# A change to a kernel

A Trainium2 kernel in Tile. Each change is traced through the code before it is run; then its result is given, and at the end why.

## The inputs

From the reference program:

~~~python
kernel_name = 'mk_adj_resnorm_d4_adj_512_239d31'
~~~

The reference program's inputs, by name, type and shape:

~~~text
x: float32 [3327, 512]
adj: int32 [3327, 3327]
L0_gnn_W: float32 [8, 512, 64]
L0_gnn_a1: float32 [8, 64]
L0_gnn_a2: float32 [8, 64]
L1_gnn_W_self: float32 [512, 512]
L1_gnn_b_self: float32 [512]
L1_gnn_W_nb: float32 [512, 512]
L1_gnn_b_nb: float32 [512]
L1_gnn_W_comb: float32 [1024, 512]
L1_gnn_b_comb: float32 [512]
L2_gnn_W_nb: float32 [512, 512]
L2_gnn_b_nb: float32 [512]
L2_gnn_W_line: float32 [512, 512]
L2_gnn_b_line: float32 [512]
L3_gnn_W: float32 [4, 128, 128]
L3_gnn_a: float32 [4, 256]
~~~

## The kernel

This version passes the check below. Parts that the changes do not touch are left out, as marked.

~~~python
from contextlib import ExitStack
import concourse.bass as bass
import concourse.tile as tile
from concourse import mybir
from concourse.masks import make_identity
from concourse._compat import with_exitstack
F32 = mybir.dt.float32
BF16 = mybir.dt.bfloat16
FP8 = mybir.dt.float8e4
F32R = mybir.dt.float32r
I32 = mybir.dt.int32
I8 = mybir.dt.int8
# ... lines 13 to 18 left out
PSUM = bass.MemoryType.PSUM
DRAM = bass.MemoryType.DRAM
P = 128
# ... lines 22 to 27 left out
def general_path(
    ctx: ExitStack,
# ... lines 30 to 48 left out
):
    nc = tc.nc
    N, D = x.shape
    NB = (N + P - 1) // P
# ... lines 53 to 57 left out
    const = ctx.enter_context(tc.tile_pool(name="const", bufs=1))
    dram = ctx.enter_context(tc.tile_pool(name="dram", bufs=1, space=DRAM))
# ... lines 60 to 88 left out
    def load_block(t, src, b):
        if src is not x:
# ... lines 91 to 104 left out
    def layernorm_store(fin, y, b, dst):
# ... lines 106 to 109 left out
        rs = fin.tile([P, 1], F32, name="rs")
        nc.gpsimd.tensor_scalar(rs, mv[:, 1:2], EPS, 1.0, ALU.add, ALU.mult)
        nc.gpsimd.tensor_tensor(rs, rs, mhalf, ALU.pow)
        o = fin.tile([P, D], F32, name="o")
        nc.vector.tensor_scalar(o, y, mv[:, 0:1], rs, ALU.subtract, ALU.mult)
        if dst is not out:
# ... lines 116 to 127 left out
    def gat(lname, src, dst, H, OUT, load_weights, first):
        FUSED = OUT < P
        M = OUT + 1 if FUSED else OUT
        HM = H * M
        with ExitStack() as lay:
            keep = lay.enter_context(tc.tile_pool(name=lname + "keep", bufs=1))
# ... lines 134 to 144 left out
            with tc.tile_pool(name=lname + "pw", bufs=1) as wp, \
                    tc.tile_pool(name=lname + "px", bufs=3) as xp, \
                    tc.tile_pool(name=lname + "pp", bufs=2, space=PSUM) as ps:
# ... lines 148 to 154 left out
                for b in range(NB):
                    xb = xp.tile([P, D], F32, name="xb")
                    load_block(xb, src, b)
                    pt = ps.tile([P, DC, P], F32, name="pt")
                    for c in range(DC):
                        nc.tensor.transpose(pt[:, c, :], xb[:, c * P:(c + 1) * P], ident)
# ... lines 161 to 179 left out
            with ExitStack() as pa:
                one = pa.enter_context(tc.tile_pool(name=lname + "a1", bufs=1))
                two = pa.enter_context(tc.tile_pool(name=lname + "a2", bufs=2))
                ps = pa.enter_context(tc.tile_pool(name=lname + "ap", bufs=4, space=PSUM))
# ... lines 184 to 217 left out
            with tc.tile_pool(name=lname + "s", bufs=2) as sp, \
                    tc.tile_pool(name=lname + "sp", bufs=2, space=PSUM) as ps:
# ... lines 220 to 233 left out
            with ExitStack() as pm:
                one = pm.enter_context(tc.tile_pool(name=lname + "m1", bufs=1))
                two = pm.enter_context(tc.tile_pool(name=lname + "m2", bufs=2))
                tp = pm.enter_context(tc.tile_pool(name=lname + "mt", bufs=4))
                fin = pm.enter_context(tc.tile_pool(name=lname + "mf", bufs=2))
# ... lines 239 to 244 left out
                with tc.tile_pool(name=lname + "cp", bufs=1, space=PSUM) as ps:
# ... lines 246 to 252 left out
                ps = pm.enter_context(tc.tile_pool(name=lname + "mp", bufs=2, space=PSUM))
                G = 512 // M
                for b0, nb in chunks(7):
# ... lines 256 to 267 left out
                        acc = ps.tile([P, 2, 512], F32, name="acc")
# ... lines 269 to 312 left out
                    for q in range(nb):
                        xb = fin.tile([P, D], F32, name="xb")
                        load_block(xb, src, b0 + q)
                        hq = hb[:, q].rearrange("p h o -> p (h o)")
                        e = fin.tile([P, D], F32, name="e")
                        nc.vector.tensor_scalar(e, hq, 0.0, None, ALU.min)
                        nc.scalar.activation(e, e, AF.Exp)
                        nc.vector.tensor_scalar(hq, hq, 0.0, None, ALU.max)
                        nc.vector.scalar_tensor_tensor(e, e, -1.0, hq, ALU.add, ALU.add)
                        nc.vector.tensor_add(e, e, xb)
                        layernorm_store(fin, e, b0 + q, dst)
    def aggregate(lname, src, dst, edge, rrow, load_weights, dense):
        with ExitStack() as lay:
            one = lay.enter_context(tc.tile_pool(name=lname + "1", bufs=1))
            two = lay.enter_context(tc.tile_pool(name=lname + "2", bufs=2))
            three = lay.enter_context(tc.tile_pool(name=lname + "3", bufs=3))
            fin = lay.enter_context(tc.tile_pool(name=lname + "f", bufs=2))
            pa = lay.enter_context(tc.tile_pool(name=lname + "pa", bufs=1, space=PSUM))
            ps = lay.enter_context(tc.tile_pool(name=lname + "ps", bufs=2, space=PSUM))
# ... lines 332 to 341 left out
                acc = pa.tile([P, DC, 512], F32, name="acc")
# ... lines 343 to 349 left out
                at = two.tile([P, DC, 4 * P], F32, name="at")
# ... lines 351 to 369 left out
    def l0_weights(wp, xp):
        H, _, OUT = l0_w.shape
# ... lines 372 to 395 left out
    def l1_dense(one, fin, ps, weights, b0, nb, at, xt, xr, dst):
# ... lines 397 to 406 left out
        for q in range(nb):
            po = ps.tile([P, D], F32, name="po")
            for c in range(2 * DC):
                nc.tensor.matmul(po, comb[:, c, q * P:(q + 1) * P], wc[:, c, :],
                                 start=c == 0, stop=c == 2 * DC - 1)
            y = fin.tile([P, D], F32, name="e")
            nc.vector.tensor_add(y, po, bc)
# ... lines 414 to 426 left out
    def l2_dense(one, fin, ps, weights, b0, nb, at, xt, xr, dst):
        wn, wl, bn, bl = weights
        for q in range(nb):
            z = []
            for name, w, bias, v in (("xj", wn, bn, at), ("xi", wl, bl, xt)):
                po = ps.tile([P, D], F32, name="po")
                for c in range(DC):
                    nc.tensor.matmul(po, v[:, c, q * P:(q + 1) * P], w[:, c, :],
                                     start=c == 0, stop=c == DC - 1)
                zz = fin.tile([P, D], F32, name=name)
                nc.vector.tensor_add(zz, po, bias)
# ... lines 438 to 480 left out
LATE0 = 16
EARLY = 4
FIRST = 1
# ... lines 484 to 487 left out
class EdgeList:
    def __init__(self, pool, name, cuts, room, near, far, K, at):
        self.cuts, self.room, self.near, self.far, self.K, self.at = cuts, room, near, far, K, at
        L = self.L = -(-room // P)
        self.up, self.down = -(-near // P), (room - far) // P
# ... lines 493 to 496 left out
class Banks:
    def __init__(self, rest, **pools):
        self.rest, self.pools, self.shared = rest, pools, {}
    def tile(self, *args, **kw):
        tag = kw.pop("tag", kw["name"])
        tag = self.shared.get(tag, tag)
        return self.pools.get(tag, self.rest).tile(*args, tag=tag, **kw)
class Ring:
    def __init__(self, width, *tiles):
        self.parts = [t[:, :t.shape[1] // width * width].rearrange("p (n w) -> p n w", w=width) for t in tiles]
        self.part, self.at, self.live = 0, 0, []
# ... lines 508 to 510 left out
    def take(self, g):
        while self.at + g > self.parts[self.part].shape[1]:
            self.part, self.at = (self.part + 1) % len(self.parts), 0
        part, at = self.part, self.at
# ... lines 515 to 520 left out
class Sums(list):
    turn = 0
class Stages:
    def __init__(self, newest=False):
        self.live, self.newest = [], newest
    def add(self, stages):
        self.live.append(stages)
    def step(self):
        for stages in self.live[::-1] if self.newest else list(self.live):
            if next(stages, self) is self:
                self.live.remove(stages)
    def drain(self, between=lambda: None):
        while self.live:
# ... lines 534 to 536 left out
def sparse_path(ctx, tc, flag_i, x, adj, l0_w, l0_a1, l0_a2, l1_w_self, l1_b_self, l1_w_nb, l1_b_nb,
                l1_w_comb, l1_b_comb, l2_w_nb, l2_b_nb, l2_w_line, l2_b_line, l3_w, l3_a, out):
    nc = tc.nc
    N, D = x.shape
    NB = (N + P - 1) // P
# ... lines 542 to 548 left out
    def pool_in(lay, name, bufs=1, **kw):
        return lay.enter_context(tc.tile_pool(name=name, bufs=bufs, reuse_waits="tile", **kw))
    const = pool_in(ctx, "s_const")
    dram = ctx.enter_context(tc.tile_pool(name="s_dram", bufs=1, space=DRAM))
    keep = pool_in(ctx, "s_keep")
    order = [*range(1, FIRST + 1), 0, *range(FIRST + 1, NB)]
    lists = []
    for b in range(NB):
        lists.append([])
        if b:
# ... lines 559 to 562 left out
            for l in lists[b]:
                if l.up < l.L:
                    nc.gpsimd.memset(l.idx[:, l.up:], 0)
# ... lines 566 to 568 left out
    chunks_of = [sum(l.up for l in ls) for ls in lists]
    chunks_all = [sum(l.L for l in ls) for ls in lists]
    def mixed():
        left, ahead = list(range(1, NB - 1)), 0
        mean = sum(chunks_of[1:]) / (NB - 1)
        while left:
# ... lines 575 to 578 left out
    weave = list(mixed())
# ... lines 580 to 606 left out
    slot = iota("slot", KMAX, I16, 1, 0, 0)
# ... lines 608 to 615 left out
    before = const.tile([P, P], BF16, name="before")
# ... lines 617 to 637 left out
    H0, _, OUT0 = l0_w.shape
    H3, _, OUT3 = l3_w.shape
    ROWS = N + 3
    t0_d = dram.tile([ROWS, H0 * (OUT0 + 2)], F32, name="t0_d")
# ... lines 642 to 656 left out
    def transposed(pool, ps, src, xsum=None, b=0):
# ... lines 658 to 661 left out
        if xsum is None:
# ... lines 663 to 672 left out
    def times(ps, xt, w):
        po = ps.tile([P, D], F32, name="po")
        for c in range(DC):
            nc.tensor.matmul(po, xt[:, c, :], w[:, c], start=c == 0, stop=c == DC - 1)
        return po
# ... lines 678 to 695 left out
    def newton(fin, mv, r0):
        rs = fin.tile([P, 1], F32, name="rs")
        nc.vector.scalar_tensor_tensor(rs, mv[:, 1:2], EPS, r0, ALU.add, ALU.mult)
        nc.vector.scalar_tensor_tensor(rs, rs, -0.5, r0, ALU.mult, ALU.mult)
        nc.vector.scalar_tensor_tensor(rs, rs, 1.5, r0, ALU.add, ALU.mult)
        return rs
    def pieces(t3, t, src=None):
        src = t if src is None else src
# ... lines 704 to 710 left out
    def scaled(o, y, mv, rs):
        nc.vector.tensor_scalar(o, y, mv[:, 0:1], rs, ALU.subtract, ALU.mult)
    def scaled_by_act(o, y, nm, rs):
        nc.vector.tensor_mul(nm[:, 0:1], nm[:, 0:1], rs)
        nc.scalar.activation(o, y, AF.Identity, bias=nm[:, 0:1], scale=rs)
    def structure(big, mid, ps, m0):
# ... lines 717 to 738 left out
        ms = masks(order[0], fetch(order[0]))
        yield None
        for k, b in enumerate(order):
            ab = fetch(order[k + 1]) if k + 1 < NB else None
            if b == 0:
                nc.vector.tensor_add(deg[:, 0:1], half[:, 0, 0:1], half[:, 1, 0:1])
                ms = masks(order[k + 1], ab)
# ... lines 746 to 753 left out
            for l in lists[b]:
# ... lines 755 to 760 left out
                for s in range(n):
                    nc.vector.max(out=cand[:, s, :], in_=val[:, cuts[s]:cuts[s + 1]])
                    if s == n // 2:
                        if ab is not None:
                            ms = masks(order[k + 1], ab)
# ... lines 766 to 774 left out
                some = mid.tile([P, K], F32, name="some")
# ... lines 776 to 798 left out
                spans = [[(0, c0, min(G, l.up - c0))] for c0 in range(0, l.up, G)]
# ... lines 800 to 846 left out
    def groups(ring, blocks=range(NB), whole=False, first=()):
        for b in blocks:
            at = 0
            for l in lists[b]:
                c0, end = 0, l.L if whole else l.up
                while c0 < end:
# ... lines 853 to 869 left out
    def kept(sall, b, at, g):
        if sall is None or b == 0:
# ... lines 872 to 875 left out
    def select(pool, which, c0, g, dtype=F32, s=None):
        kw = {} if s is None else dict(saturate=False)
        s = pool.tile([P, GROUP, P], dtype, name="sel") if s is None else s
# ... lines 879 to 881 left out
    class Gat:
        def __init__(self, name, table, H, OUT, w, k):
# ... lines 884 to 889 left out
            self.written, self.later, self.space = 0, [], None
            self.turn, self.pinned, self.held = 0, False, [0, 0]
        def products(self, ps, xt):
            pw = []
            for s in range(2):
                pw.append(ps.tile([P, self.w.shape[3]], F32, name="po"))
# ... lines 896 to 898 left out
        def write(self, b, pool, pw, lift=None):
            H, OUT = self.H, self.OUT
            hh = H // 2
            tb = pool.tile([P, H, self.M], F32, name="tg", **({} if self.k == 0 else dict(bufs=1)))
            for s in range(2):
# ... lines 904 to 907 left out
                if lift is not None:
# ... lines 909 to 1014 left out
        def open_first(self, pool, ps, pacc):
# ... lines 1016 to 1044 left out
            self.acc = [pacc.tile([P, hh, OUT + 1], F32, name=f"acc0{s}") for s in range(2)]
# ... lines 1046 to 1048 left out
        def spaces(self):
            if self.space is None:
                return self.spare.pop(0), None
            t, n = self.space(), self.H * (self.OUT + 1)
# ... lines 1053 to 1062 left out
        def first_block(self, b, pool, ul, G, wt):
# ... lines 1064 to 1069 left out
            wt = pool.tile([P, H, P], F32, name="wt") if wt is None else wt
# ... lines 1071 to 1076 left out
            if self.space is None:
# ... lines 1078 to 1099 left out
        def group(self, item, pools, accs, done, sall=None):
            b, l, c0, g, at = item
            ring, sp, pacc, pone = pools
            H, OUT, M = self.H, self.OUT, self.M
# ... lines 1104 to 1111 left out
            na = min(g, max(0, l.up - c0))
# ... lines 1113 to 1119 left out
            for t, k, q0, q1 in parts:
                if q0 < q1:
                    o = t[:, q0 * P:q1 * P] if t is far else t[:, :(q1 - q0) * P]
# ... lines 1123 to 1127 left out
            for t, k, q0, q1 in parts:
                o, dk = ds[:, q0 * P:q1 * P], dgs[:, l.at, k:k + 1]
                if t is not far:
# ... lines 1131 to 1134 left out
            pg = pone.tile([P, 512], F32, name="pg")
            n = 1 if self.k else 3
            pe = pg[:, :GROUP * n * 2 * H].rearrange("p (c k h) -> p c h k", c=GROUP, k=n)
            w = pg[:, GROUP * n * 2 * H:GROUP * (2 * n + 1) * H].rearrange("p (c h) -> p c h", c=GROUP)
            for c in range(g):
                po = pg[:, c * n * 2 * H:(c + 1) * n * 2 * H]
                if n == 3:
                    nc.tensor.matmul(po, ds[:, c * P:(c + 1) * P],
                                     self.own[:, :, :, b].rearrange("p k h -> p (k h)"), start=True, stop=True)
                    continue
                for k in range(3):
                    nc.tensor.matmul(po, ds[:, c * P:(c + 1) * P], self.own[:, k, :, b],
                                     start=k == 0, stop=k == 2)
            S = sp.tile([P, GROUP, P], F32, name="sel")
            if have is None:
                turned = pg[:, 256:].bitcast(BF16)
# ... lines 1151 to 1163 left out
            if have is None:
# ... lines 1165 to 1172 left out
            while self.held[self.turn] if at == 0 else b not in accs:
                yield
            if at == 0:
                accs[b] = self.sums(pacc, self.turn)
                self.turn ^= not self.pinned
            for c in range(g):
                m = l.places(c0 + c, whole)
                last = at + c == total - 1
                if last and not whole:
                    while b not in self.factors:
# ... lines 1183 to 1193 left out
        def open_column(self, pool):
            H, OUT, M = self.H, self.OUT, self.M
# ... lines 1196 to 1211 left out
        def column(self, b, pool):
            H = self.H
            up = pool.tile([P, H, P], F32, name="upc", bufs=3)
            nc.sync.dma_start(up.rearrange("p h i -> p (h i)"),
# ... lines 1216 to 1218 left out
            for h in range(H):
                nc.vector.scalar_tensor_tensor(up[:, h, :], up[:, h, :], self.least[:, h:h + 1], col0[:, b, :],
                                               ALU.max, ALU.mult)
            self.factors[b] = up
# ... lines 1223 to 1225 left out
            acc = Sums(pacc.tile([P, 512], F32, name="acc", tag=f"acc{turn}")[:, :hh * self.M]
                       .rearrange("p (h m) -> p h m", h=hh) for s in range(2))
            acc.turn = turn
            return acc
        def open_dense(self, pool, ps, pacc, *spaces):
            H, OUT, M = self.H, self.OUT, self.M
            hh = H // 2
            self.pinned, self.turn = True, 0
            self.up, *self.wt = [t.rearrange("p (h i) -> p h i", i=P) for t in spaces[:3]]
# ... lines 1235 to 1240 left out
            for s in range(2):
                pf = ps.tile([P, hh * P], F32, name="pf", tag="po")
                nc.tensor.matmul(pf, ones, self.wt[0][:, s * hh:(s + 1) * hh], start=True, stop=True)
                nc.scalar.activation(self.up[:, s * hh:(s + 1) * hh], pf.rearrange("p (h i) -> p h i", i=P),
                                     AF.Exp, scale=1.0 - GAT_ALPHA)
                yield
            while self.held[1]:
                yield
            self.nil = pool.tile([1, OUT + 1], F32, name="nil")
            nc.vector.memset(self.nil, 0.0)
            self.acc = [pacc.tile([P, hh * P], F32, name="acct", tag="acc1") for s in range(2)]
            for s in range(2):
                nc.tensor.matmul(self.acc[s][:OUT + 1], self.nil, self.up[0:1, s * hh:(s + 1) * hh],
                                 start=True, stop=False)
            self.opened = True
        def dense(self, j, pool, ps, pacc, done):
            H, OUT, M = self.H, self.OUT, self.M
            hh = H // 2
            assert self.opened
            m = LAST if j == NB - 1 else P
            gd, wt = self.gd[j % 3], self.wt[j % 2]
            for p0, p1 in rows_of(j):
                nc.sync.dma_start(gd[p0:p1], self.table[2 + j * P + p0:2 + j * P + p1, :])
            yield
            g = gd.rearrange("p (h m) -> p h m", m=M)
            fs = pool.tile([P, 2, H], F32, name="fs", bufs=2)
            nc.vector.tensor_sub(fs[:m, 0], g[:m, :, OUT], self.cmax[:m])
            nc.scalar.activation(fs[:m, 1], fs[:m, 0], AF.Exp, scale=GAT_ALPHA - 1.0)
            nc.scalar.activation(g[:m, :, OUT], fs[:m, 0], AF.Exp)
            yield
            for h in range(H):
                nc.scalar.activation(g[:m, h, :OUT], g[:m, h, :OUT], AF.Identity, scale=g[:m, h, OUT:OUT + 1])
            nc.vector.tensor_tensor(wt[:m], self.up[:m], fs[:m, 1, :, None].to_broadcast([m, H, P]), ALU.max)
            nc.vector.tensor_mul(wt[:m], wt[:m], row0[:m, j, None, :].to_broadcast([m, H, P]))
            yield
            def out(h):
                return self.acc[h // hh][:OUT + 1, h % hh * P:(h % hh + 1) * P]
            for h in range(H):
                nc.tensor.matmul(out(h), g[:m, h, :OUT + 1], wt[:m, h, :], start=False, stop=False)
            if j < NB - 1:
                return
            yield
            g = self.gd[0].rearrange("p (h m) -> p h m", m=M)[0:1]
            nc.sync.dma_start(self.gd[0][0:1], self.table[0:1, :])
            nl = pool.tile([P, 1], F32, name="nl")
            nc.vector.tensor_scalar(nl, deg[:, 0:1], 0.0, None, ALU.is_equal)
            pl = ps.tile([P, 512], F32, name="pl", tag="tr")
            nc.tensor.matmul(pl[0:1, :P], nl, ident, start=True, stop=True)
            lone = pool.tile([1, P], F32, name="lone")
            nc.scalar.copy(lone, pl[0:1, :P])
            nc.vector.tensor_scalar(g[:, :, OUT], g[:, :, OUT], 0.0, 1.0, ALU.mult, ALU.add)
            yield
            for h in range(H):
                nc.tensor.matmul(out(h), g[:, h, :OUT + 1], lone, start=False, stop=False)
            for s in range(2):
                nc.tensor.matmul(self.acc[s][:OUT + 1], self.nil, self.up[0:1, s * hh:(s + 1) * hh],
                                 start=False, stop=True)
            turned = self.wt[0].rearrange("p (s h) i -> p s (h i)", s=2)[:OUT + 1]
            for s in range(2):
                nc.scalar.copy(turned[:, s], self.acc[s][:OUT + 1])
            yield
            acc = self.sums(pacc, 1)
            for h in range(H):
                nc.tensor.transpose(acc[h // hh][:, h % hh, :OUT + 1],
                                    turned[:, h // hh, h % hh * P:(h % hh + 1) * P], ident[:OUT + 1, :OUT + 1])
            self.pinned = False
            done(0, acc)
        def divided(self, fin, acc, h):
            H, OUT = self.H, self.OUT
            hh = H // 2
            h = h.rearrange("p (s h o) -> p s h o", s=2, h=hh)
            rden = fin.tile([P, 2, hh, 1], F32, name="rden")
            for s in range(2):
                nc.vector.tensor_scalar(rden[:, s], acc[s][:, :, OUT:OUT + 1], 1e-30, None, ALU.max)
            nc.vector.reciprocal(rden, rden)
            for s in range(2):
                for k in range(hh):
                    nc.scalar.activation(h[:, s, k], acc[s][:, k, :OUT], AF.Identity, scale=rden[:, s, k])
        def summed(self, fin, acc, xb):
            hq = acc
            if isinstance(acc, list):
                hq = fin.tile([P, D], F32, name="h")
                self.divided(fin, acc, hq)
                self.held[acc.turn] = 0
            e = fin.tile([P, D], F32, name="e")
            nc.scalar.activation(e, hq, AF.Exp)
            yield
            nc.vector.scalar_tensor_tensor(hq, hq, 0.0, xb, ALU.max, ALU.add)
            nm = fin.tile([P, 2], F32, name="nm")
            nc.vector.scalar_tensor_tensor(e, e, 1.0, hq, ALU.min, ALU.add, accum_out=nm[:, 0:1])
            nc.vector.tensor_scalar(nm[:, 0:1], nm[:, 0:1], -1.0 / D, None, ALU.mult)
            nc.scalar.activation(hq, e, AF.Square, bias=nm[:, 0:1], accum_out=nm[:, 1:2])
            if self.k == 0:
                for _ in range(AHEAD):
                    yield
                rs = fin.tile([P, 1], F32, name="rs")
                nc.gpsimd.tensor_scalar(rs, nm[:, 1:2], 1.0 / D, EPS, ALU.mult, ALU.add)
                nc.gpsimd.tensor_tensor(rs, rs, mhalf, ALU.pow)
                yield
            else:
                r0 = fin.tile([P, 1], F32, name="r0")
                nc.scalar.activation(r0, nm[:, 1:2], AF.Ln, bias=eps, scale=1.0 / D)
                nc.scalar.activation(r0, r0, AF.Exp, scale=-0.5)
                yield
                rs = fin.tile([P, 1], F32, name="rs")
                nc.vector.scalar_tensor_tensor(rs, nm[:, 1:2], EPS * D, r0, ALU.add, ALU.mult)
                nc.vector.scalar_tensor_tensor(rs, rs, -0.5 / D, r0, ALU.mult, ALU.mult)
                nc.vector.scalar_tensor_tensor(rs, rs, 1.5, r0, ALU.add, ALU.mult)
            return e, nm, rs
    def by_heads(w, c, H):
        return w[:, c].rearrange("p s (h m) -> p s h m", h=H // 2)[:, :, :, 1:1 + D // H]
    def score_weights(w, tmp, a, H, OUT):
        hh = H // 2
        for c in range(DC):
            for k in range(2):
                pr = tmp.tile([P, 2, hh, OUT], F32, name="pr")
                nc.vector.tensor_mul(pr, by_heads(w, c, H), a[:, k].rearrange("p (s h) o -> p s h o", s=2))
                score = w[:, c].rearrange("p s (h m) -> p s h m", h=hh)
                nc.vector.tensor_reduce(score[:, :, :, k * (OUT + 1)], pr, AX.X, ALU.add)
            nc.vector.tensor_scalar(score[:, :, :, OUT + 2], score[:, :, :, OUT + 1], GAT_ALPHA, None, ALU.mult)
    wpool = pool_in(ctx, "s_w")
    bias1 = wpool.tile([P, D], F32, name="bias1")
    row0 = wpool.tile([P, NB, P], FP8, name="row0")
    near0 = wpool.tile([P, NB, P], FP8, name="near0")
    col0 = wpool.tile([P, NB, P], FP8, name="col0")
    xres = [wpool.tile([P, D], F32, name=f"xres{b}") for b in range(NB)]
    lay, listlay, wxlay = ExitStack(), ExitStack(), ExitStack()
    room = pool_in(ctx, "s_rows")
    rows = room.tile([P, RING], F32, name="gt", tag="ring")
    big = pool_in(listlay, "l0big")
    def lent(n, dtype=F32):
        nonlocal free
        at, free = free, free + n * mybir.dt.size(dtype) // 4
        return rows[:, at:free].bitcast(dtype)
    free = 0
    code = iota("code", NP, U16, 1, 2, 0, big)
    rooms = big.tile([1, NL, 8], BF16, name="rooms")
    nc.gpsimd.memset(rooms, 0.0)
    for l in (l for ls in lists for l in ls):
        for k, v in ((1, l.room), (3, -l.room), (6, -2 * l.room)):
            nc.gpsimd.memset(rooms[:, l.at, k:k + 1], float(v))
    mid = pool_in(listlay, "l0mid")
    wx = pool_in(wxlay, "l1wx", side="right").tile([P, DC, D], F32, name="wx")
    wn = pool_in(lay, "l1wn", side="right").tile([P, DC, D], F32, name="wn1")
    work = Stages()
    with ExitStack() as pro:
        wp = pool_in(pro, "l0pw", side="right")
        xp = pool_in(pro, "l0px", 2, side="right")
        ps3 = pool_in(pro, "l0pp3", 3, space=PSUM)
        ps2 = pool_in(pro, "l0pp2", 2, space=PSUM)
        ps1 = pool_in(pro, "l0pp1", 1, space=PSUM)
        ps = Banks(ps1, po=ps3, tr=ps2)
        banks = Banks(ps1, pv=ps2)
        m0 = lent(NP, BF16)
        made = structure(big, mid, banks, m0)
        w0 = lent(DC * (D + 3 * H0)).rearrange("p (c s o) -> p c s o", c=DC, s=2)
        a0 = lent(2 * D).rearrange("p (s h o) -> p s h o", s=2, h=H0)
        for s, src in enumerate((l0_a1, l0_a2)):
            nc.sync.dma_start(a0[:, s].rearrange("p h o -> p (h o)"), row(src, H0 * OUT0))
        for c in range(DC):
            for s in range(2):
                nc.sync.dma_start(by_heads(w0, c, H0)[:, s],
                                  l0_w[s * H0 // 2:(s + 1) * H0 // 2, c * P:(c + 1) * P, :].rearrange("h p o -> p h o"))
        g0 = Gat("g0", t0_d, H0, OUT0, w0, 0)
# ... lines 1405 to 1407 left out
        score_weights(w0, xp, a0, H0, OUT0)
        def projection(b):
# ... lines 1410 to 1412 left out
            xt = transposed(xp, ps, xres[b], g0.xsum, b)
            yield
            pw = g0.products(ps, xt)
            yield
            g0.write(b, xp, pw)
        def fused_weights():
# ... lines 1419 to 1422 left out
            with nc.allow_non_contiguous_dma(reason="two small biases"):
                nc.sync.dma_start(bs[:, :DC, 0], l1_b_self.rearrange("(c p) -> p c", p=P))
                nc.sync.dma_start(bs[:, DC:, 0], l1_b_nb.rearrange("(c p) -> p c", p=P))
            for s, (src, o) in enumerate(((l1_w_self, wx), (l1_w_nb, wn))):
                for i in range(DC):
                    raw = xp.tile([P, D], F32, name="raw")
                    nc.sync.dma_start(raw, src[i * P:(i + 1) * P, :])
                    yield
                    rt = transposed(xp, ps, raw)
                    yield
                    po = times(ps, rt, wc[:, s * DC:(s + 1) * DC, :])
                    nc.scalar.copy(o[:, i, :], po)
            yield
            pb = ps.tile([P, D], F32, name="po")
            for k in range(2 * DC):
                bb = wp.tile([P, P], F32, name="bb", bufs=2)
                nc.vector.tensor_copy(bb, bs[:, k].to_broadcast([P, P]))
                nc.tensor.matmul(pb, bb, wc[:, k, :], start=k == 0, stop=k == 2 * DC - 1)
            nc.vector.tensor_add(bias1, pb, bias1)
        def first_rows():
            zeros16 = lent(3 * D, BF16)
            nc.gpsimd.memset(zeros16, 0.0)
            zero = zeros16[0:1, :]
            for r in (0, 1, ROWS - 1):
                for k in range(2):
                    nc.sync.dma_start(t1_d[r:r + 1, k * D:(k + 1) * D], zeros16[0:1, :2 * D].bitcast(F32))
                nc.sync.dma_start(t2_d[r:r + 1, :], zero)
            so_far = lent(NP, I16)
            nc.gpsimd.memset(rows[:, free:], 0.0)
            near = so_far.bitcast(BF16)
            nc.vector.tensor_tensor_scan(so_far, m0, m0, 0.0, ALU.add, ALU.bypass)
            for o in (row0, near0):
                if o is near0:
                    nc.vector.scalar_tensor_tensor(near, so_far, KEEP, m0, ALU.is_le, ALU.mult)
                for c0 in range(0, NB, 8):
                    g = min(8, NB - c0)
                    yield
                    pt = banks.tile([P, 8, P], BF16, name="lp")
                    for c in range(g):
                        src = m0 if o is row0 else near
                        nc.tensor.transpose(pt[:, c, :], src[:, (c0 + c) * P:(c0 + c + 1) * P], ident16)
                    nc.scalar.activation(o[:, c0:c0 + g, :], pt[:, :g, :], AF.Identity, saturate=False)
        ready, whole = -1, True
        def more(n=1):
            nonlocal ready, whole
            for k in range(n):
                b = next(made, None)
                whole = b is not None or ready == NB - 1
                ready = ready if b is None else b
        fused, rows01 = Stages(), Stages()
        for t in range(NB):
            work.add(projection(t))
            work.step()
            more(3)
            if t == 9:
                fused.add(fused_weights())
            if t == 10:
                rows01.add(first_rows())
            fused.step()
            rows01.step()
        work.drain(more)
        rows01.drain(more)
        g0.head(xp, ps)
        g0.finish(xp, ps)
        fused.drain()
        while not whole:
            more()
    pools = (Ring(H0 * (OUT0 + 2), rows), pool_in(lay, "l0s", 2, side="right"),
             pool_in(lay, "l0pa", 2, space=PSUM), pool_in(lay, "l0p2", 2, space=PSUM))
    fin = pool_in(lay, "l0f", side="right")
    ps = pool_in(lay, "l0p1", 1, space=PSUM)
    banks.rest, banks.pools, banks.shared = ps, {}, dict(lp="tr", pv="po")
    accs, xin = {}, {}
    def layer0(b, acc):
        work.add(layer0_end(b, acc))
    def layer0_end(b, acc):
        yield
        x1 = xres[b]
        e, nm, rs = yield from g0.summed(fin, acc, x1)
        scaled_by_act(x1, e, nm, rs)
        xt = transposed(fin, ps, x1)
        yield
        t2 = fin.tile([P, 2, D], F32R, name="t2", bufs=2)
        po = times(ps, xt, wn)
# ... lines 1507 to 1516 stand in the diff
    wn2 = None
    def transposed_weights():
        n = len(raws) - 2
        jobs = [(src, o, k) for src, o in ((l2_w_nb, wn2), (l2_w_line, wl2)) for k in range(DC)]
        def fetch(i):
            src, _, k = jobs[i]
            nc.sync.dma_start(raws[i % n], src[k * P:(k + 1) * P, :])
        for i in range(n):
            fetch(i)
        yield
        for i, (_, o, k) in enumerate(jobs):
            yield
            pt = ps.tile([P, DC, P], F32, name="pt", tag="tr")
            for c in range(DC):
                nc.tensor.transpose(pt[:, c, :], raws[i % n][:, c * P:(c + 1) * P], ident)
            nc.scalar.copy(o[:, :, k * P:(k + 1) * P], pt)
            if i + n < len(jobs):
                fetch(i + n)
    w2lay, dlay = ExitStack(), ExitStack()
    def feed():
        left = list(range(NB))
        blocks = [b for b in order if b]
        for n, b in enumerate(blocks):
            if n == len(blocks) - DENSE - 2:
                assert wn2 is not None
                dp = pool_in(dlay, "l0d")
                work.add(g0.open_dense(fin, ps, pools[2], dp.tile([P, H0 * P], F32, name="up"),
                                       *[raws[-1 - k] for k in range(2)],
                                       *[dp.tile([P, H0 * g0.M], F32, name=f"gd{k}") for k in range(3)]))
            for item in groups(pools[0], (b,), True, () if n else (1, 2)):
                yield item
                for _ in range(2):
                    if left and n >= len(blocks) - DENSE:
                        yield left.pop(0)
        yield from left
    for k, item in enumerate(feed()):
        if isinstance(item, int):
            work.add(g0.dense(item, fin, ps, pools[2], layer0))
        else:
            while ready < order.index(item[0]):
# ... lines 1557 to 1563 stand in the diff
            wp = pool_in(w2lay, "l2w")
            wn2 = wp.tile([P, DC, D], F32, name="wn2")
            wl2 = wp.tile([P, DC, D], F32, name="wl2")
            places = aside.tile([P, MORE], F32, name="raw", tag="aside")
# ... lines 1568 to 1579 stand in the diff
    nc.vector.tensor_scalar(rnear, rdeg[:, 0:1], KEEP, None, ALU.min)
    nc.vector.reciprocal(rdeg, rdeg)
    nc.vector.reciprocal(rnear, rnear)
    def woven(ring):
        c0, n = 0, 0
        for item in groups(ring, weave, first=(1, 2)):
            yield item
            n += 1
            if c0 < NB and n % 6 == 0:
                g = min(GROUP, NB - c0, ring.ahead())
                yield 0, None, c0, g, c0
                c0 += g
        while c0 < NB:
            g = min(GROUP, NB - c0, ring.ahead())
            yield 0, None, c0, g, c0
            c0 += g
    def mean_group(item, table, whole0, done, firsts, sall=None):
        b, l, c0, g, at = item
        n = NB if b == 0 else chunks_of[b]
        if b == 0:
            G = ring.take(g)
            for c in range(g):
                m = LAST if c0 + c == NB - 1 else P
                r0 = 2 + (c0 + c) * P
                nc.gpsimd.dma_start(G[:m, c, :], table[r0:r0 + m, :])
            yield
            S = sp.tile([P, GROUP, P], F32R, name="selr")
            nc.scalar.activation(S[:, :g], whole0[:, c0:c0 + g, :], AF.Identity)
        else:
            G = gather(ring, table, l, c0, g)
            yield
            if sall is None:
                if at + g == n:
                    near = sp.tile([P, P], F32R, name="near", bufs=2)
                    nc.scalar.activation(near, col0[:, b, :], AF.Identity)
                S = sp.tile([P, GROUP, P], F32R, name="selr")
                nc.vector.tensor_tensor(S[:, :g], lane1[:, None, :].to_broadcast([P, g, P]),
                                        l.dst[:, c0:c0 + g, None].to_broadcast([P, g, P]), ALU.is_equal)
            else:
                S = select(sp, l.dst, c0, g, BF16, kept(sall, b, at, g))
                if l.places(c0 + g - 1) < P:
                    few = sp.tile([P, P], BF16, name="few")
                    nc.scalar.activation(few, S[:, g - 1], AF.Identity)
        yield
        if at == 0:
            accs[b] = (pacc if b else paccz).tile([P, D], F32, name="acc")
        for c in range(g):
            if b and at + c == n - 1:
                for k in range(firsts[0].shape[1]):
                    nc.tensor.matmul(accs[b], col0[:, b, :] if sall else near, firsts[0][:, k],
                                     start=False, stop=False)
            m = l.places(c0 + c) if b else LAST if c0 + c == NB - 1 else P
            chosen = few[:m] if b and sall and m < P else S[:m, c, :]
            parts = G[:m, c, :] if sall else G[:m, c, :].bitcast(F32R)
            top = parts.shape[1] // D - 1
            for k in range(top + 1):
                nc.tensor.matmul(accs[b], chosen, parts[:, k * D:(k + 1) * D],
                                 start=at + c + k == 0, stop=k == top and at + c == n - 1)
        ring.done()
        if at + g == n:
            done(b, accs.pop(b))
    ends = Stages()
    def both():
        work.step()
        ends.step()
    extra = aside.tile([P, MORE], F32R, name="gn", tag="aside")
    ring = Ring(2 * D, room.tile([P, RING], F32R, name="gm", tag="ring").bitcast(F32),
                extra[:, :4 * D].bitcast(F32))
    mlay = ExitStack()
    pacc = pool_in(mlay, "l1pa", 2, space=PSUM)
    left0 = [0]
    with ExitStack() as lay:
        fin = pool_in(lay, "l1f", 2)
        wp = pool_in(lay, "l2b")
        bn = wp.tile([P, D], F32, name="bn")
        nc.sync.dma_start(bn, row(l2_b_nb, D))
        bl = wp.tile([P, D], F32, name="bl")
        nc.sync.dma_start(bl, row(l2_b_line, D))
        sp = pool_in(lay, "l1s", 3)
        ps = pool_in(lay, "l1ps", 2, space=PSUM)
        acc0 = pool_in(lay, "l1p0", space=PSUM).tile([P, D], F32, name="acc0")
        paccz = pool_in(lay, "l1pz", space=PSUM)
        nd = [0]
# ... lines 1663 to 1669 stand in the diff
            yield
            zb = xin.get(b)
            if zb is None:
                zb = fin.tile([P, D], F32, name="tb")
            nc.scalar.copy(zb, times(ps, xt, wx))
            if b in xin:
                return
            store(z1_d, b, zb)
        def layer1_end(b, acc):
            yield
            zb = xin.pop(b)
            y = fin.tile([P, D], F32, name="e")
            nc.vector.scalar_tensor_tensor(y, acc, rdeg[:, b:b + 1], zb, ALU.mult, ALU.add)
            nc.vector.tensor_add(y, y, bias1)
            nc.vector.scalar_tensor_tensor(y, y, 0.0, xres[b], ALU.max, ALU.add)
            mv = moments(fin, y)
            rs = yield from root(fin, mv)
            x2 = xres[b]
            scaled(x2, y, mv, rs)
            yield
            xt = transposed(xts, ps, x2)
            yield
            po = times(ps, xt, wn2)
            yield
            tb = fin.tile([P, D], F32, name="tb")
            nc.vector.tensor_add(tb, po, bn)
            t3 = fin.tile([P, 3, D], BF16, name="t3")
            if b not in weave[-LATE:]:
                ends.add(own_part(b, xt))
            elif b != weave[-1]:
                late.append(b)
            else:
                ends.add(own_part(b, xt))
                for k in range(2):
                    ends.add(own_parts(late[k::2]))
            yield from pieces(t3, tb)
            store(t2_d, b, t3.rearrange("p s d -> p (s d)"), 2)
            yield
            m = LAST if b == NB - 1 else P
            nd[0] += 1
            for k in range(3):
                nc.tensor.matmul(acc0, near0[:m, b, :], t3[:m, k], start=nd[0] == 1 and k == 0,
                                 stop=nd[0] == NB and k == 2)
            if nd[0] == NB:
                yield
                y = fin.tile([P, D], F32, name="e")
                nc.scalar.mul(y, acc0, rnear)
                yield
                nc.vector.scalar_tensor_tensor(y, y, SAGE_ALPHA, y, ALU.mult, ALU.max)
                nc.vector.tensor_add(xres[0], y, xres[0])
        def own_part(b, xt=None):
            yield
            if xt is None:
                xt = transposed(xts, ps, xres[b])
                yield
            po = times(ps, xt, wl2)
            yield
            xi = fin.tile([P, D], F32, name="xi")
            nc.vector.tensor_add(xi, po, bl)
            nc.vector.scalar_tensor_tensor(xi, xi, SAGE_ALPHA, xi, ALU.mult, ALU.max)
            nc.vector.tensor_add(xres[b], xi, xres[b])
        def own_parts(bs):
            for b in bs:
                yield from own_part(b)
        def made(b):
            xin[b] = fin.tile([P, D], F32, name="zb", bufs=3)
            if b < NB - LATE0 + EARLY:
                load(xin[b], z1_d, b)
            else:
                ends.add(self_part(b))
        for b in early:
            ends.add(self_part(b))
        ends.drain()
        for item in woven(ring):
            b, at = item[0], item[4]
            if at == 0 and b or b == 0 and at + item[3] == NB:
                made(b)
            work.add(mean_group(item, t1_d, row0, lambda b, acc: ends.add(layer1_end(b, acc)), [first]))
# ... lines 1748 to 1750 left out
        while work.live:
            both()
        while nd[0] < NB:
# ... lines 1754 to 1758 left out
        sall = [(0, pool_in(ctx, "s_alla", side="right").tile([P, split, P], FP8, name="salla"))]
# ... lines 1760 to 1763 left out
        for _ in range(2):
            work.add(mean_group(next(nexts), t2_d, None, second, firsts, sall))
            work.step()
        ends.drain()
    w2lay.close()
    sall.append((split, pool_in(ctx, "s_allb").tile([P, NC - split, P], FP8, name="sallb")))
    nc.scalar.preload_act_table_set("natural_log_exp_and_others")
    with ExitStack() as lay:
        fin = pool_in(lay, "l2f", 2)
        sp = pool_in(lay, "l2s", 1)
        ps = pool_in(lay, "l2p2", 2, space=PSUM)
        pacc0 = pool_in(lay, "l2p0", space=PSUM)
# ... lines 1776 to 1803 left out
        def layer2_end(b, acc):
# ... lines 1805 to 1813 left out
            rs = yield from power(fin, mv)
            scaled(xres[b], y, mv, rs)
            yield
            while b and g3.holding > g3.opened:
# ... lines 1818 to 1821 left out
            while b and not (g3.opened and (g3.spare or g3.space) and g3.free):
# ... lines 1823 to 1831 left out
            if b == 0:
                yield from g3.open_first(fin, ps, pacc0)
# ... lines 1834 to 1837 left out
            yield from g3.first_block(b, fin, ul, G, wt)
            if wt is None:
# ... lines 1840 to 1843 left out
        for item in nexts:
            work.add(mean_group(item, t2_d, None, second, firsts, sall))
# ... lines 1846 to 1850 left out
        def space():
            return ring.take(2).rearrange("p c w -> p (c w)").bitcast(F32)
        g3.space = space
        while work.live or ends.live:
# ... lines 1855 to 1859 left out
    with ExitStack() as lay:
        pools = (Ring(H3 * (OUT3 + 2), extra, rows), pool_in(lay, "l3s", 3),
                 pool_in(lay, "l3pa", 2, space=PSUM), pool_in(lay, "l3p1", 3, space=PSUM))
        fin = pool_in(lay, "l3f", 2)
        def layer3(b, acc):
            ends.add(layer3_end(b, acc))
        def layer3_end(b, acc):
            yield
            e, nm, rs = yield from g3.summed(fin, acc, xres[b])
            o = fin.tile([P, D], F32, name="o")
            scaled_by_act(o, e, nm, rs)
            store(out, b, o)
        def verdict():
# ... lines 1873 to 1891 left out
            pt = pools[3].tile([P, 512], F32, name="pg")
            nc.tensor.matmul(pt[0:1, 0:1], tot[:, 0:1], ones[:, 0:1], start=True, stop=True)
            nc.vector.tensor_copy(flag_i, pt[0:1, 0:1])
        ends.newest = True
        ends.add(g3.open_column(fin))
        for k, item in enumerate(groups(pools[0], range(1, NB), first=(1, 2))):
            if item[4] == 0:
                ends.add(g3.column(item[0], fin))
            work.add(g3.group(item, pools, accs, layer3, sall))
# ... lines 1901 to 1905 left out
        while work.live or ends.live:
            both()
@with_exitstack
def kernel_body(ctx: ExitStack, tc: tile.TileContext, *args):
    nc = tc.nc
    pool = ctx.enter_context(tc.tile_pool(name="flagp", bufs=1))
# ... lines 1912 to 1920 left out
def kernel(**inputs):
# ... lines 1922 to 1924 left out
    from concourse import mybir as _mybir
    from concourse.bass_utils import run_bass_kernel_spmd as _run
    nc = _bacc.Bacc("TRN2", target_bir_lowering=False, num_devices=1)
    arrays, args = {}, []
    for name in _INS:
        a = _np.ascontiguousarray(inputs[name])
        arrays[f"in_{name}_dram"] = a
        args.append(nc.dram_tensor(f"in_{name}_dram", a.shape, _mybir.dt.from_np(a.dtype), kind="ExternalInput").ap())
    for i, (shape, dtype) in enumerate(_OUTS):
        dt = _mybir.dt.from_np(_np.dtype(dtype))
        args.append(nc.dram_tensor(f"out_{i}_dram", shape, dt, kind="ExternalOutput").ap())
# ... lines 1936 to 1940 left out
~~~

## The check

Each version is built for the chip and then run in the instruction-level simulator with its race detector on. The run must end, and the outputs must be finite and agree with the reference within bounds. A version can fail by a data race, a semaphore race, a deadlock, NaN or inf, wrong values, a read of memory that it has not written, or a refusal by the build. The simulator fills memory that was never written with NaN and refuses most reads of bytes that still belong to an earlier tile. Tile gives a tile its slot at its first write; tiles of one tag take their slots in the order in which the code first writes them, while other ready work may be reordered; a deadlock over slots is found when the kernel is built.

## Change 1, to the kernel above

~~~diff
--- before.py
+++ after.py
@@ -1507,10 +1507,9 @@
         nc.scalar.copy(t2[:, 0], po)
         nc.vector.tensor_sub(t2[:, 1], po, t2[:, 0].bitcast(F32))
         store(t1_d, b, t2.bitcast(F32).rearrange("p s d -> p (s d)"), 2)
-        if b >= NB - LATE0:
+        if b >= NB - LATE0 or not b:
             return
-        if b:
-            yield
+        yield
         zb = fin.tile([P, D], F32, name="zb0", tag="e")
         nc.scalar.copy(zb, times(ps, xt, wx))
         store(z1_d, b, zb)
@@ -1557,7 +1556,7 @@
                 more()
             work.add(g0.group(item, pools, accs, layer0))
         work.step()
-        more()
+        more(1 + k % 2)
         if ready == NB - 1 and wn2 is None:
             listlay.close()
             aside = pool_in(ctx, "s_more")
@@ -1568,12 +1567,13 @@
             raws = [places[:, k * D:(k + 1) * D] for k in range(2)]
             raws += [places[:, (k + 1) * H0 * P:(k + 2) * H0 * P] for k in range(2)]
             work.add(transposed_weights())
-    ps = Banks(ps, acc0=pools[2])
-    ps.shared = dict(po="acc0")
+    ps = Banks(ps, pg=pools[3])
+    ps.shared = dict(po="pg")
+    work.newest = True
+    ctx.enter_context(tc.manual_schedule())
     work.drain()
     dlay.close()
     lay.close()
-    ctx.enter_context(tc.manual_schedule())
     nc.vector.tensor_add(deg, half[:, 0, :], half[:, 1, :])
     nc.vector.tensor_add(deg[:, 1:], deg[:, 1:], dgs[:, :, 1])
     nc.vector.tensor_scalar(rdeg, deg, 1.0, None, ALU.max)
@@ -1663,7 +1663,7 @@
         xts = pool_in(lay, "l1xt", 3)
         first = extra[:, 4 * D:].rearrange("p (s d) -> p s d", s=2)
         nc.sync.dma_start(first.bitcast(F32), t1_d[2:2 + P, :])
-        early, late = list(range(NB - LATE0, NB - LATE0 + EARLY)), []
+        early, late = [*range(NB - LATE0, NB - LATE0 + EARLY), 0], []
         def self_part(b):
             yield
             xt = transposed(xts, ps, xres[b])
~~~

### Trace

1. Hunks, in order.
   - `layer0_end`: block 0 now returns after the `t1_d` store, so it no longer writes `z1_d` block 0. Blocks 1 to NB-LATE0-1 keep their yield.
   - Feed loop: `more(1 + k % 2)` advances `structure` once or twice per item.
   - Drain: `po` moves from tag `acc0` in `pools[2]` to tag `pg` in `pools[3]` (PSUM). `work.newest` becomes True. Manual scheduling starts before `work.drain()`.
   - Layer 1: `early` gains block 0 as a fifth member. It touches tags `xt`, `po`, `tr`, `tb` and `z1_d`.

2. Who writes `z1_d` block 0 now? `made(0)` takes `if b < NB - LATE0 + EARLY: load(xin[b], z1_d, b)`, so a writer is required. `for b in early: ends.add(self_part(b))` includes 0. There `xin.get(0)` is None because `made` has not run, so `zb` is tag `tb`. `if b in xin: return` is not taken, and `store(z1_d, b, zb)` runs. `ends.drain()` stands before `for item in woven(ring)`, so the store is traced before the load, and Tile orders that DRAM pair.

3. Is the operand the same? The old path used `xt` from `x1 = xres[0]` and `wx`. The new path transposes `xres[0]`. That tile is written by `scaled_by_act(x1, ...)` in `layer0_end(0)`, which ends inside `work.drain()`. The next printed writes to `xres[0]` are in `layer1_end`, after the early drain. `wx` is read by later `self_part` calls too, so it is still open. The value is right.

4. Do five early parts fit three `xt` slots in manual order? `ends.drain()` steps all five together: a yield, then five transposes, then five `times`.
   - Call the PE work T1..T5 then M1..M5, and the PSUM-to-SBUF copies C1..C5.
   - `ps` has 2 slots per tag. T3 needs C1, T4 needs C2, T5 needs C3, and C1..C3 fill the three `xt` slots.
   - C4 waits for M1, which PE reaches after T5. C5 waits for M2, and M1 and M2 take the two `po` slots, both free.
   - M3 needs the first `zb` copy, which stands after C5. C5 needs only M2.
   The chain is acyclic at five parts. A sixth would make T6 wait for C4 with M1 behind T6, but there is none. `transposed`'s body is partly left out; one copy per call is assumed.

5. `tb` has 2 slots. Part 3's copy waits for part 1's store, which is issued in the same step as its copy. No cycle arises there.

6. `more(2)`: can it run past the end? `next(made, None)` returns None afterwards and `ready = ready if b is None else b` keeps NB-1. `listlay.close()` then happens after every instruction of `structure` has been traced. An earlier `ready` only makes lists available sooner, and `assert wn2 is not None` becomes easier to meet. The ring and gather order do not depend on it. This hunk closes.

7. PSUM: `Banks.tile` pops the tag, maps `po` to `pg`, and allocates from `pools[3]`. The group's own call is `pone.tile([P, 512], F32, name="pg")`. Is a second tag created? Banks maps `pv` to tag `po`, the tag of `ps.tile(..., name="po")`, so the name serves as the tag. The banks are `l0pa` 2x2, `l0p2` 2 and `l0p1` with `po` and `tr` 2, eight in all, with no new tag. `po` is [P, D] F32, within one bank. In `layer0_end` its readers follow `times` directly: the copy, the subtraction, or the `zb` copy. A `po` alone therefore does not hold a slot across a yield.

8. Newest first against `dense`, whose buffers are shared by hand: `gd[j % 3]` and `wt[j % 2]`. Were all steps newest first and the dense items on consecutive steps, the DMA of j would be traced before the matmuls of j-3, on the same `gd`. The flag is set only after the feed loop, and every `dense` has had its first step by then.
   - At the step before the last loop step, NB-1 does its DMA; NB-4's matmuls came a step earlier.
   - The last loop step: NB-1 does `fs`, NB-2 writes `wt[(NB-2)%2]`, and NB-3, which read `wt[(NB-3)%2]`, the other buffer, is gone.
   - Drain step 1: NB-1 writes `wt[(NB-1)%2]` while NB-2 reads its own.
   - Step 2: NB-1 does its matmuls.
   - Step 3: the DMA to `gd[0]`, with every older `dense` gone.
   `fs` has 2 slots. NB-1 takes the slot of NB-3, whose last read was in the loop. The closing `stop=True` matmuls come two steps after NB-2's. The dense part closes.

9. `acc = self.sums(pacc, 1)` needs both `acc1` slots of `acct`. Their copies to `turned` stand a step earlier. `pl`, tag `tr`, is written and copied in one step, as is `pt` in `transposed_weights`. No wait is met by a later instruction of the same queue.

10. Could `layer0_end` instances overlap in the manual drain? `fin` is `l0f` with one buffer. `e` is written by ACT in `summed`, then 2 + AHEAD yields pass before `scaled_by_act` reads it on ACT. If another instance wrote `e` between these, ACT would wait for a later instruction of its own queue. Block 0's instance is added at drain step 5 (DMA at 3, matmuls and copy at 4, `done` at 5) and writes `e` at about step 7, so a sparse end already live when the drain starts has around six steps to finish. Two sparse ends close together would be the danger. Their spacing depends on NB and on DENSE, AHEAD and the items per block, these last three in left-out lines. `yield from left` puts leftover dense items after the last sparse group, if any remain.

11. Sparse groups still live under newest first could run `last` before a middle group if several were waiting on `b not in accs`. Groups that are not waiting keep their one-stage lead, which preserves order. Whether any waits there is in the same unseen counts.

12. Weighing: the data moves are closed by `early` containing 0 and by `ends.drain()` before `woven`. The early drain fits exactly at five. No wrong value or unwritten read follows from a printed line. What remains is a possible slot cycle on `e` or `h` in the now manual drain, or a group order problem there, neither shown by the printed lines. The riskiest new access is the load of `z1_d` block 0, closed by `store(z1_d, b, zb)` in `self_part(0)`. The forecast is a pass, with deadlock as the main alternative.

Verdict before the run: it passes the check (chance of passing: 62 in 100).

### Result

The version deadlocked.

~~~text
DeadlockException: Deadlock detected!
Tile h_7887 (needed by I-7892, InstActivation from kernel.py::1318) is waiting for a slot of tag 'h' (without tag= or offset=, a tile's tag is its name) of pool 'l0f' (bufs=1); all of that tag's slots are held by h_7872.
If the tiles on a line above must be live at the same time, raise bufs= for their tag or give some of them another tag.
  line 1936, in kernel: with _tile.TileContext(nc) as tc:
~~~

## Trying a fix

Steps 10 and 12 name this cycle. In the message it closes on `h`: I-7892, an activation filling h_7887, needs the one `l0f` slot that h_7872 holds. Moving `manual_schedule` ahead of `work.drain()` fixed that order, so that line alone moves back.

~~~diff
--- before.py
+++ after.py
@@ -1571,8 +1571,8 @@
     ps.shared = dict(po="pg")
     work.newest = True
-    ctx.enter_context(tc.manual_schedule())
     work.drain()
     dlay.close()
     lay.close()
+    ctx.enter_context(tc.manual_schedule())
     nc.vector.tensor_add(deg, half[:, 0, :], half[:, 1, :])
     nc.vector.tensor_add(deg[:, 1:], deg[:, 1:], dgs[:, :, 1])
~~~

During the drain Tile may again run the older end's `Square` ahead of the newer end's writes to `h`, and likewise its `scaled_by_act` for `e`. The later end follows the earlier one in each tag, so no slot cycle should remain. Newest-first stepping, `po` on `pg` and the early part for block 0 stay. The remaining risks are the group order under newest first and the five early parts under manual scheduling, both resting partly on left-out lines; a pass is likely. Chance of passing: 82 in 100.

The patched version passed the check.

The pass confirms that returning `manual_schedule` behind the drain removes the slot deadlock with newest-first stepping kept; the patched version was not run on a chip. It cures the fault for the check, and it gives up manual ordering during `work.drain()`. Reverting only `work.newest = True` was not tried, and neither `po` on `pg` nor the early part for block 0 was tested alone.

## Why change 1 failed

Under `manual_schedule`, each engine keeps the order in which the code traces its instructions. A tile whose slot is freed only by a later instruction of the same queue then waits forever. In `summed`, `h` is last written by ACT's `AF.Square`, one `yield` after `divided`. Before the change the drain was ordered automatically, so a ready Square could go ahead of the waiting write.

The build stopped on that wait: I-7892, one of the writes of `divided` to the second `h`, stands on ACT ahead of the Square that would free h_7872. The message does not show which two ends these are, or whether newest-first stepping put them in that order.

On a chip. The build stops while the instructions are being ordered, so no program exists and nothing reaches a chip.

The trace in hindsight. Step 10 quoted the right pool and mechanism, but followed only `e`, and measured distance only between block 0's end and "a sparse end already live". It named two ends close together as the danger and left their spacing open. It passed over `hq = fin.tile([P, D], F32, name="h")`, which step 12 names in passing and which is the first of the two large tiles that a second end asks for in `summed`. Under `self.live[::-1]` a newer end one stage behind is traced before the older end's Square; that follows from `step` alone.

Step 11 treated newest-first as a question of group order and did not apply it to ends. Step 12 then counted an open cycle as improbable, although the forecast named deadlock as the main alternative. The spacing needed left-out lines, but the exposure of the single-slot pool did not.

The patched version keeps the early parts and the `pg` slots, and its pass agrees with the conclusions of steps 4 and 7. Step 8 has a harmless miscount: by its own numbering the closing `stop=True` matmuls come at drain step 4, three steps after NB-2's at step 1, not two.

To carry over. When manual ordering is extended over generators that share a pool, or the stepping order of such generators is changed, list every tile held across a yield. With all `bufs` slots of its tag in use, check whether a further instance's first write can be traced before the last access that frees its slot, on the same queue or through a chain of queues.
